# A change to a kernel

A Trainium2 kernel in raw Bass. Each change is traced through the code before it is run; then its result is given, and at the end why.

## The inputs

The reference program's inputs, by name, type and shape:

~~~text
dense_ctx: float32 [1024, 16]
ids: int32 [1024, 39]
tbl_0: float32 [125000, 16]
tbl_1: float32 [1000, 16]
tbl_2: float32 [1250, 16]
tbl_3: float32 [12500, 16]
tbl_4: float32 [1000, 16]
tbl_5: float32 [12500, 16]
tbl_6: float32 [125000, 16]
tbl_7: float32 [1000, 16]
tbl_8: float32 [125000, 16]
tbl_9: float32 [125000, 16]
tbl_10: float32 [12500, 16]
tbl_11: float32 [12500, 16]
tbl_12: float32 [1000, 16]
tbl_13: float32 [125000, 16]
tbl_14: float32 [1250, 16]
tbl_15: float32 [1250, 16]
tbl_16: float32 [12500, 16]
tbl_17: float32 [125000, 16]
tbl_18: float32 [125000, 16]
tbl_19: float32 [1250, 16]
tbl_20: float32 [1000, 16]
tbl_21: float32 [12500, 16]
tbl_22: float32 [125000, 16]
tbl_23: float32 [1250, 16]
tbl_24: float32 [12500, 16]
tbl_25: float32 [125000, 16]
tbl_26: float32 [12500, 16]
tbl_27: float32 [1000, 16]
tbl_28: float32 [1000, 16]
tbl_29: float32 [125000, 16]
tbl_30: float32 [1250, 16]
tbl_31: float32 [12500, 16]
tbl_32: float32 [125000, 16]
tbl_33: float32 [1250, 16]
tbl_34: float32 [1250, 16]
tbl_35: float32 [12500, 16]
tbl_36: float32 [1250, 16]
tbl_37: float32 [1250, 16]
tbl_38: float32 [125000, 16]
W_top1: float32 [272, 512]
b_top1: float32 [512]
W_top2: float32 [512, 256]
b_top2: float32 [256]
W_top3: float32 [256, 1]
L0_rec_W0: float32 [1521, 128]
L0_rec_W1: float32 [2496, 128]
L0_rec_W2: float32 [2496, 128]
L0_rec_b0: float32 [128]
L0_rec_b1: float32 [128]
L0_rec_b2: float32 [128]
~~~

## The kernel

This version passes the check below. Lines that stand in the diff are not repeated here, as marked.

~~~python
from contextlib import ExitStack
import concourse.bass as bass
from concourse import mybir
F32 = mybir.dt.float32
I32 = mybir.dt.int32
U32 = mybir.dt.uint32
ALU = mybir.AluOpType
ACT = mybir.ActivationFunctionType
AX = mybir.AxisListType
P = 128
B, F, D, L = 1024, 39, 16, 128
H = L // 2
NB = B // P
HD = D // 2
N = HD * P
BK = 512
NBK = N // BK
NST = 2 * NB
K = 3
SH = (F + 1) // 2
T0 = -(-SH // K)
# ... lines 22 to 40 stand in the diff
    w0_rows = nc.dram_tensor("w0_rows", [XR, F, L], F32, kind="Internal").ap()
    with ExitStack() as ctx:
        def sb(name, shape, dt=F32):
# ... lines 44 to 136 stand in the diff
            sp.dma_start(w0_cols[:, 0:F, :], w0v).then_inc(w0_copied, 16)
# ... lines 138 to 143 stand in the diff
                sp.dma_start(bias1[0:H, :], b1v[H:L, :]).then_inc(small_loaded, 16)
                sp.dma_start(bias1[H:L, :], b1v[0:H, :]).then_inc(small_loaded, 16)
                sp.dma_start(bias2[:, :], b2.rearrange("(l o) -> l o", o=1)).then_inc(small_loaded, 16)
# ... lines 147 to 323 stand in the diff
                    act.wait_ge(top_done, g + 1)
                    relu(hid1[:, m, n * BK:(n + 1) * BK], ps[g // 2][:, (g % 2) * BK:(g % 2 + 1) * BK],
                         bt1[:, m:m + 1], top_read)
                    g += 1
            for n in range(NBK):
                for m in range(M2 // P):
                    act.wait_ge(top_done, g + 1)
                    relu(hid2[:, m, n * BK:(n + 1) * BK], ps[(g % 8) // 2][:, (g % 2) * BK:(g % 2 + 1) * BK],
                         bt2[:, m:m + 1], top_read)
                    g += 1
            for n in range(NBK):
                act.wait_ge(top_done, g + 1)
                nc.scalar.activation(y[:, n * BK:(n + 1) * BK], ps[(g % 8) // 2][0:1, (g % 2) * BK:(g % 2 + 1) * BK],
                                     ACT.Copy).then_inc(top_read, 1)
# ... lines 338 to 406 stand in the diff
                        mm = nc.tensor.matmul(bank(g), w[:, m * P:(m + 1) * P], v[:, n * BK:(n + 1) * BK],
                                              start=(q == 0), stop=(q == len(parts) - 1))
                    mm.then_inc(top_done, 1)
                    g += 1
            for n in range(NBK):
                pe.wait_ge(top_read, (n + 1) * (M1 // P))
                for m in range(M2 // P):
                    if g - 8 >= (n + 1) * (M1 // P):
                        pe.wait_ge(top_read, g - 7)
                    for q in range(M1 // P):
                        mm = nc.tensor.matmul(bank(g), wt2[:, q, m * P:(m + 1) * P], hid1[:, q, n * BK:(n + 1) * BK],
                                              start=(q == 0), stop=(q == M1 // P - 1))
                    mm.then_inc(top_done, 1)
                    g += 1
            for n in range(NBK):
                pe.wait_ge(top_read, NBK * M1 // P + (n + 1) * (M2 // P))
                for q in range(M2 // P):
                    mm = nc.tensor.matmul(bank(g)[0:1, :], wt3[:, q:q + 1], hid2[:, q, n * BK:(n + 1) * BK],
                                          start=(q == 0), stop=(q == M2 // P - 1))
                mm.then_inc(top_done, 1)
                g += 1
_TBL = [f"tbl_{f}" for f in range(F)]
_INS = (["dense_ctx", "ids"] + _TBL + ["W_top1", "b_top1", "W_top2", "b_top2", "W_top3"]
        + ["L0_rec_W0", "L0_rec_W1", "L0_rec_W2", "L0_rec_b0", "L0_rec_b1", "L0_rec_b2"])
def kernel(**inputs):
    import numpy as _np
    import concourse.bacc as _bacc
    from concourse import mybir as _mybir
    from concourse.bass_utils import run_bass_kernel_spmd as _run
    nc = _bacc.Bacc("TRN2", target_bir_lowering=False, num_devices=1)
    arrays, aps = {}, {}
    for name in _INS:
        a = _np.ascontiguousarray(inputs[name])
        arrays[f"in_{name}_dram"] = a
        aps[name] = nc.dram_tensor(f"in_{name}_dram", a.shape, _mybir.dt.from_np(a.dtype), kind="ExternalInput").ap()
    out = nc.dram_tensor("out_0_dram", (B, 1), F32, kind="ExternalOutput").ap()
    args = [aps["dense_ctx"], aps["ids"], [aps[n] for n in _TBL]] + [aps[n] for n in _INS[2 + F:]]
    cin_tower(nc, *args, out)
    r = _run(nc, [arrays], core_ids=[0])
    return r.results[0]["out_0_dram"]
~~~

## The check

Each version is built for the chip and then run in the instruction-level simulator with its race detector on. The run must end, and the outputs must be finite and agree with the reference within bounds. A version can fail by a data race, a semaphore race, a deadlock, NaN or inf, wrong values, a read of memory that it has not written, or a refusal by the build. The simulator fills memory that was never written with NaN and refuses most reads of bytes that still belong to an earlier tile. The race detector takes semaphore waits and drains, with what follows from them, as order. Queue order serves between TensorE's matmuls and transposes, except in the row-tile case below; on another engine it does not order a compute instruction's write after an earlier compute instruction's read, whatever the distance. It also counts as data races, when nothing orders them, two engines on one PSUM bank and 32-partition quadrant, reads included; two matmuls from different row tiles of one tiling mode into one bank and quadrant; and two Pool instructions in which different Q7 cores both read or both write the same 16 partitions, the cores being counted from each operand's start partition. A wait on an engine's compute instruction covers its earlier compute instructions. Most reads of SBUF or PSUM bytes last written under another tensor's name are refused, padding included.

## Change 1, to the kernel above

~~~diff
--- before.py
+++ after.py
@@ -22,19 +22,59 @@
 R0 = K * F
 XR = F + T0 * K - 1
 T1 = -(-F // 2)
-RING = 5
 DN = 16
 M1, M2 = 512, 256
-HEAD = T0 + T1
+F32R = mybir.dt.float32r
+KINDS0 = "FDFFDFF"
+KINDS1 = "".join("G" if t % 2 == 0 else "D" if t % 6 == 3 else "F" for t in range(T1))
+KINDS = {0: KINDS0, 1: KINDS1, 2: KINDS1}
 ROUND = T0 + 2 * T1
 PAIR = 2 * ROUND
+HEAD = T0 + T1
+ROUND_KINDS = KINDS[0] + KINDS[2] + KINDS[1]
+HEAD_KINDS = KINDS[0] + KINDS[1]
+PAIR_KINDS = ROUND_KINDS + ROUND_KINDS
+LAST_KINDS = ROUND_KINDS + KINDS[2]
+RING = 4
+SPLIT_RING = 3
+XS_RING = 3
+LAG_SUB = 2
+LAG_READ = 3
+def kind(kinds, i):
+    return kinds[i] if i >= 0 else HEAD_KINDS[i + HEAD]
+def splits(kinds, i, which="DG"):
+    if i >= 0:
+        return sum(k in which for k in kinds[:i + 1])
+    return -sum(k in which for k in HEAD_KINDS[i + 1 + HEAD:])
+def total(which, j):
+    return sum(k in which for k in HEAD_KINDS) + j * sum(k in which for k in PAIR_KINDS)
 def slot(i):
     return i % RING if i >= 0 else (PAIR + i) % RING
+def split_slot(kinds, i):
+    n = splits(kinds, i) - 1
+    return n % SPLIT_RING if n >= 0 else (splits(PAIR_KINDS, PAIR - 1) + n) % SPLIT_RING
 def before(i):
     m = i - 1
     while slot(m) != slot(i):
         m -= 1
     return m
+def split_before(kinds, i):
+    m = i - 1
+    while m >= -HEAD and (kind(kinds, m) == "F" or split_slot(kinds, m) != split_slot(kinds, i)):
+        m -= 1
+    return m if m >= -HEAD else None
+def start(j):
+    return HEAD + PAIR * j
+def rows1(t):
+    return P if 2 * t + 1 < F else H
+def which_tile(kinds, i):
+    if i < 0:
+        i += HEAD
+        return (0, i) if i < T0 else (1, i - T0)
+    if kinds is LAST_KINDS and i >= ROUND:
+        return 2, i - ROUND
+    i %= ROUND
+    return (0, i) if i < T0 else (2, i - T0) if i < T0 + T1 else (1, i - T0 - T1)
 def cin_tower(nc, dense, ids, tables, w_top1, b_top1, w_top2, b_top2, w_top3, w0, w1, w2, b0, b1, b2, out):
     xT = nc.dram_tensor("xT", [NB, 2, XR, N], F32, kind="Internal").ap()
     w0_cols = nc.dram_tensor("w0_cols", [F, XR, L], F32, kind="Internal").ap()
@@ -44,93 +84,144 @@
             return ctx.enter_context(nc.sbuf_tensor(name, shape, dt))
         def sem(name):
             return ctx.enter_context(nc.semaphore(name))
-        ps = [ctx.enter_context(nc.psum_tensor(n, [P, N], F32)) for n in ("cur0", "cur1", "cur2", "spare")]
-        cur0, cur1, cur2, spare = ps
+        curA, curB, h1, h2 = [ctx.enter_context(nc.psum_tensor(n, [P, N], F32)) for n in ("curA", "curB", "h1", "h2")]
         ident = sb("ident", [P, P])
         idx = sb("idx", [P, F], I32)
         emb = sb("emb", [P, F * D])
-        xc = sb("xc", [F, 2, N])
+        dn = sb("dn", [P, NB, DN])
+        xc = sb("xc", [F, N])
         xk = sb("xk", [R0, N])
-        xs = sb("xs", [R0, T0, N])
+        xs = sb("xs", [R0, XS_RING, N])
         xr = sb("xr", [P, T1, N])
         z = sb("z", [P, RING, N])
-        h1 = sb("h1", [P, N])
-        h2 = sb("h2", [P, N])
+        zh = sb("zh", [P, SPLIT_RING, N], F32R)
+        zl = sb("zl", [P, SPLIT_RING, N], F32R)
         direct = sb("direct", [P, N])
         last = sb("last", [P, N])
-        w0s = sb("w0s", [P, T0, L])
-        w1s = sb("w1s", [P, T1, L])
-        w2s = sb("w2s", [P, T1, L])
+        zA = sb("zA", [P, B])
+        zB = sb("zB", [P, B])
+        sumA = sb("sumA", [P, P])
+        sumB = sb("sumB", [P, P])
         bias0 = sb("bias0", [P, 1])
         bias1 = sb("bias1", [P, 1])
         bias2 = sb("bias2", [P, 1])
-        zA = sb("zA", [P, B])
-        zB = sb("zB", [P, B])
-        zC = sb("zC", [DN, B])
-        sumA = sb("sumA", [P, P])
-        sumB = sb("sumB", [P, P])
-        w0t = z[:, 0, 0:T0 * L].rearrange("p (t l) -> p t l", t=T0)
-        dn = z[:, 1, 0:NB * DN].rearrange("p (j c) -> p j c", j=NB)
+        bt1 = sb("bt1", [P, M1 // P])
+        bt2 = sb("bt2", [P, M2 // P])
+        wt3 = sb("wt3", [P, M2 // P])
+        wf = {n: sb(f"wf{n}", [P, KINDS[n].count("F"), L]) for n in KINDS}
+        wh = {n: sb(f"wh{n}", [P, len(KINDS[n]) - KINDS[n].count("F"), L], F32R) for n in KINDS}
+        wl = {n: sb(f"wl{n}", [P, len(KINDS[n]) - KINDS[n].count("F"), L], F32R) for n in KINDS}
+        def full_at(n, t):
+            return KINDS[n][:t].count("F")
+        def split_at(n, t):
+            return t - full_at(n, t)
+        per = N // L
+        stage = {0: xr[:, 0:1, :].rearrange("p a (t l) -> p (a t) l", l=L)[:, 0:T0, :],
+                 1: xr[:, 2:2 + -(-T1 // per), :].rearrange("p a (t l) -> p (a t) l", l=L)[:, 0:T1, :],
+                 2: xr[:, 5:5 + -(-T1 // per), :].rearrange("p a (t l) -> p (a t) l", l=L)[:, 0:T1, :]}
+        w0t = xr[:, 1:2, :].rearrange("p a (t l) -> p (a t) l", l=L)[:, 0:T0, :]
+        emb1 = zB[:, 0:F * D]
         hid1 = xr[:, 0:M1 // P, :]
         hid2 = xr[:, 4:4 + M2 // P, :]
         y = xr[0:1, 6, :]
-        wA = sb("wA", [P, M1])
-        wB = sb("wB", [P, M1])
-        wC = sb("wC", [DN, M1])
-        wt2 = sb("wt2", [P, M1 // P, M2])
-        wt3 = sb("wt3", [P, M2 // P])
-        bt1 = sb("bt1", [P, M1 // P])
-        bt2 = sb("bt2", [P, M2 // P])
+        wA = xr[:, 7, 0:M1]
+        wB = xr[:, 7, M1:2 * M1]
+        wC = xr[0:DN, 8, 0:M1]
+        wt2 = xr[:, 9, :].rearrange("p (k n) -> p k n", n=M2)
+        zC = xr[0:DN, 10, :]
+        TOP_SLOTS = 11
         ident_zeroed = sem("ident_zeroed")
         ident_ready = sem("ident_ready")
         idx_loaded = sem("idx_loaded")
         gathered = sem("gathered")
+        emb_copied = sem("emb_copied")
         small_loaded = sem("small_loaded")
         weights_loaded = sem("weights_loaded")
         w0_copied = sem("w0_copied")
         w0_zeroed = sem("w0_zeroed")
         w0_loaded = sem("w0_loaded")
-        w0_ready = sem("w0_ready")
+        w0_summed = sem("w0_summed")
+        w_hi = sem("w_hi")
+        w_lo = sem("w_lo")
         transposed = sem("transposed")
         xc_copied = sem("xc_copied")
-        xT_written = sem("xT_written")
-        xs_loaded = sem("xs_loaded")
+        xT_written = [sem(f"xT_written{h}") for h in range(2)]
+        xk_loaded = sem("xk_loaded")
+        xs_loaded = [sem(f"xs_loaded{r}") for r in range(XS_RING)]
         xr_loaded = [sem(f"xr_loaded{q}") for q in range(T1 // 2)]
         z_ready = sem("z_ready")
+        hi_ready = sem("hi_ready")
+        lo_dve = sem("lo_dve")
+        lo_pool = sem("lo_pool")
         z_used = sem("z_used")
-        evac0 = sem("evac0")
-        evac1 = sem("evac1")
-        evac2 = sem("evac2")
+        read0 = sem("read0")
+        read1 = sem("read1")
+        read2 = sem("read2")
         sum_done = sem("sum_done")
         add_done = sem("add_done")
+        top_loaded = sem("top_loaded")
         dense_turned = sem("dense_turned")
         dense_copied = sem("dense_copied")
         top_done = sem("top_done")
         top_read = sem("top_read")
         out_written = sem("out_written")
         block = ctx.enter_context(nc.Block())
-        def first_tile(j):
-            return HEAD + PAIR * j
         @block.gpsimd
         def _(pool):
+            def load_ids(b):
+                pool.dma_start(idx[:, :], ids[bass.ds(b * P, P), :]).then_inc(idx_loaded, 16)
+            def gather(f, to):
+                nc.gpsimd.indirect_dma_start(
+                    out=to[:, f * D:(f + 1) * D], out_offset=None, in_=tables[f],
+                    in_offset=bass.IndirectOffsetOnAxis(ap=idx[:, f:f + 1].bitcast(U32), axis=0),
+                ).then_inc(gathered, 16)
+            def subtract(kinds, j, i):
+                if kind(kinds, i) == "G":
+                    r = rows1(which_tile(kinds, i)[1])
+                    q = split_slot(kinds, i)
+                    pool.wait_ge(hi_ready, total("DG", j) + splits(kinds, i))
+                    nc.gpsimd.tensor_tensor(zl[0:r, q, :], z[0:r, slot(i), :], zh[0:r, q, :],
+                                            ALU.subtract).then_inc(lo_pool, 1)
+            load_ids(0)
             nc.gpsimd.memset(ident[:], 1.0).then_inc(ident_zeroed, 1)
+            pool.wait_ge(idx_loaded, 16)
+            for f in range(F):
+                gather(f, emb)
             pool.wait_ge(ident_zeroed, 1)
             nc.gpsimd.affine_select(out=ident[:], in_=ident[:], compare_op=ALU.is_equal, fill=0.0, base=0,
                                     pattern=[[-1, P]], channel_multiplier=1).then_inc(ident_ready, 1)
-            def gather(j):
-                pool.dma_start(idx[:, :], ids[bass.ds(j * P, P), :]).then_inc(idx_loaded, 16)
-                pool.wait_ge(idx_loaded, 16 * (j + 1))
-                pool.nop(nofuse=True)
-                for f in range(F):
-                    nc.gpsimd.indirect_dma_start(
-                        out=emb[:, f * D:(f + 1) * D], out_offset=None, in_=tables[f],
-                        in_offset=bass.IndirectOffsetOnAxis(ap=idx[:, f:f + 1].bitcast(U32), axis=0),
-                    ).then_inc(gathered, 16)
-            gather(0)
-            with pool.Fori(1, NB) as j:
-                pool.wait_ge(gathered, 16 * F * j)
-                pool.wait_ge(transposed, 4 * j)
-                gather(j)
+            pool.wait_ge(gathered, 16 * F)
+            load_ids(1)
+            pool.wait_ge(idx_loaded, 32)
+            f = 0
+            while f < F - T1:
+                gather(f, emb1)
+                f += 1
+            for i in range(-HEAD, 0):
+                if i >= -T1:
+                    gather(f, emb1)
+                    f += 1
+                subtract(PAIR_KINDS, 0, i)
+            def turn(kinds, j, gathers):
+                f = 0
+                first, step = 22, (PAIR - 26) / F
+                for i in range(len(kinds)):
+                    subtract(kinds, j, i)
+                    if gathers and i == first:
+                        pool.wait_ge(gathered, 16 * F * (j + 2))
+                        pool.wait_ge(transposed, 4 * (j + 2))
+                        load_ids(j + 2)
+                    if gathers and i == first + 1:
+                        pool.wait_ge(idx_loaded, 16 * (j + 3))
+                        pool.nop(nofuse=True)
+                    while gathers and f < F and i >= first + 1 + f * step:
+                        gather(f, emb)
+                        f += 1
+                assert not gathers or f == F
+            with pool.Fori(0, NB - 2) as j:
+                turn(PAIR_KINDS, j, True)
+            turn(PAIR_KINDS, NB - 2, False)
+            turn(LAST_KINDS, NB - 1, False)
         @block.sync
         def _(sp):
             w0v = w0.rearrange("(f g) l -> f g l", f=F)
@@ -138,6 +229,13 @@
             sp.dma_start(w0_cols[:, F:XR, :], w0v[:, 0:XR - F, :]).then_inc(w0_copied, 16)
             sp.dma_start(w0_rows[0:F, :, :], w0v).then_inc(w0_copied, 16)
             sp.dma_start(w0_rows[F:XR, :, :], w0v[0:XR - F, :, :]).then_inc(w0_copied, 16)
+            full = P * (T1 - 1)
+            for w, n, cols in ((w1, 1, ((0, H, H), (H, 0, H))), (w2, 2, ((0, 0, L),))):
+                for to, fr, m in cols:
+                    sp.dma_start(stage[n][:, 0:T1 - 1, to:to + m],
+                                 w[0:full, fr:fr + m].rearrange("(t p) l -> p t l", p=P)).then_inc(weights_loaded, 16)
+                    sp.dma_start(stage[n][0:H, T1 - 1, to:to + m],
+                                 w[full:full + H, fr:fr + m]).then_inc(weights_loaded, 16)
             with nc.allow_non_contiguous_dma(reason="a few small columns"):
                 sp.dma_start(bias0[:, :], b0.rearrange("(l o) -> l o", o=1)).then_inc(small_loaded, 16)
                 b1v = b1.rearrange("(l o) -> l o", o=1)
@@ -147,177 +245,244 @@
                 sp.dma_start(bt1[:, :], b_top1.rearrange("(m p) -> p m", p=P)).then_inc(small_loaded, 16)
                 sp.dma_start(bt2[:, :], b_top2.rearrange("(m p) -> p m", p=P)).then_inc(small_loaded, 16)
                 sp.dma_start(wt3[:, :], w_top3.rearrange("(m p) o -> p (m o)", p=P)).then_inc(small_loaded, 16)
-                sp.dma_start(dn, dense.rearrange("(j p) c -> p j c", p=P)).then_inc(small_loaded, 16)
+                sp.dma_start(dn[:, :, :], dense.rearrange("(j p) c -> p j c", p=P)).then_inc(small_loaded, 16)
             sp.wait_ge(w0_copied, 64)
-            sp.wait_ge(w0_zeroed, 2)
+            sp.wait_ge(w0_zeroed, 1)
             for t in range(T0):
                 for k in range(K):
                     s = K * t + k
                     if s < SH:
                         cols = bass.AP(w0_cols.tensor, s * L, [[(XR + 1) * L, F], [1, L]])
-                        sp.dma_start(w0s[k:R0:K, t, :], cols).then_inc(w0_loaded, 16)
+                        sp.dma_start(stage[0][k:R0:K, t, :], cols).then_inc(w0_loaded, 16)
                     if 0 < s < SH:
                         rows = bass.AP(w0_rows.tensor, s * F * L, [[(F + 1) * L, F], [1, L]])
                         sp.dma_start(w0t[k:R0:K, t, :], rows).then_inc(w0_loaded, 16)
-            full = P * (T1 - 1)
-            for w, ws, cols in ((w1, w1s, ((0, H, H), (H, 0, H))), (w2, w2s, ((0, 0, L),))):
-                for to, fr, n in cols:
-                    sp.dma_start(ws[:, 0:T1 - 1, to:to + n],
-                                 w[0:full, fr:fr + n].rearrange("(t p) l -> p t l", p=P)).then_inc(weights_loaded, 16)
-                    sp.dma_start(ws[0:H, T1 - 1, to:to + n],
-                                 w[full:full + H, fr:fr + n]).then_inc(weights_loaded, 16)
-            def load_xs(j, half):
+            def load_xk(b, half):
                 for k in range(K):
-                    src = bass.AP(xT.tensor, (2 * j + half) * XR * N + k * N, [[N, F], [K * N, T0], [1, N]])
-                    sp.dma_start(xs[k:R0:K, :, :], src).then_inc(xs_loaded, 16)
-                    src = bass.AP(xT.tensor, (2 * j + half) * XR * N, [[N, F], [1, N]])
-                    sp.dma_start(xk[k:R0:K, :], src).then_inc(xs_loaded, 16)
-            def load_xr(q, j, half):
+                    src = bass.AP(xT.tensor, (2 * b + half) * XR * N, [[N, F], [1, N]])
+                    sp.dma_start(xk[k:R0:K, :], src).then_inc(xk_loaded, 16)
+            def load_xs(t, b, half):
+                for k in range(K):
+                    src = bass.AP(xT.tensor, ((2 * b + half) * XR + K * t + k) * N, [[N, F], [1, N]])
+                    sp.dma_start(xs[k:R0:K, t % XS_RING, :], src).then_inc(xs_loaded[t % XS_RING], 16)
+            def load_xr(q, b, half):
                 for par in range(2):
                     n = 2 if 4 * q + 2 + par < F else 1
-                    src = bass.AP(xT.tensor, (2 * j + half) * XR * N + (4 * q + par) * N,
-                                  [[0, H], [2 * N, n], [1, N]])
+                    src = bass.AP(xT.tensor, ((2 * b + half) * XR + 4 * q + par) * N, [[0, H], [2 * N, n], [1, N]])
                     sp.dma_start(xr[par * H:par * H + H, 2 * q:2 * q + n, :], src).then_inc(xr_loaded[q], 16)
-            def round_loads(s, base, j_next, half_next):
-                sp.wait_ge(xT_written, 32 * (j_next + 1))
-                sp.wait_ge(z_ready, base - T1)
-                load_xs(j_next, half_next)
+            def first_xs(b, half):
+                load_xk(b, half)
+                for t in range(XS_RING):
+                    load_xs(t, b, half)
+            def round_loads(s, j, i, b, half, b2, half2):
+                for t in range(XS_RING, T0):
+                    sp.wait_ge(z_ready, start(j) + i + t - XS_RING + 1)
+                    load_xs(t, b, half)
                 for q in range(T1 // 2):
-                    sp.wait_ge(z_ready, base + T0 + 2 * q + 2)
-                    load_xr(q, j_next, half_next)
-            sp.wait_ge(xT_written, 32)
-            load_xs(0, 0)
-            for q in range(T1 // 2):
+                    sp.wait_ge(z_ready, start(j) + i + T0 + 2 * q + 2)
+                    load_xr(q, b, half)
+                if b2 is not None:
+                    sp.wait_ge(xT_written[half2], 32 * (b2 + 1))
+                    first_xs(b2, half2)
+            sp.wait_ge(xT_written[0], 32)
+            first_xs(0, 0)
+            sp.wait_ge(w_lo, sum(len(k) - k.count("F") for k in KINDS.values()))
+            sp.wait_ge(w_hi, sum(len(k) for k in KINDS.values()))
+            for t in range(XS_RING, T0):
+                sp.wait_ge(z_ready, t - XS_RING + 1)
+                load_xs(t, 0, 0)
+                load_xr(t - XS_RING, 0, 0)
+            for q in range(T0 - XS_RING, T1 // 2):
                 load_xr(q, 0, 0)
-            sp.dma_start(wA[0:H, :], w_top1[H:2 * H, :]).then_inc(small_loaded, 16)
-            sp.dma_start(wA[H:P, :], w_top1[0:H, :]).then_inc(small_loaded, 16)
-            sp.dma_start(wB[:, :], w_top1[P:2 * P, :]).then_inc(small_loaded, 16)
-            sp.dma_start(wC[:, :], w_top1[2 * P:2 * P + DN, :]).then_inc(small_loaded, 16)
-            sp.dma_start(wt2[:, :, :], w_top2.rearrange("(k p) n -> p k n", p=P)).then_inc(small_loaded, 16)
+            sp.wait_ge(z_ready, T0)
+            sp.wait_ge(xT_written[1], 32)
+            first_xs(0, 1)
             with sp.Fori(0, NB - 1) as j:
-                round_loads(2 * j, first_tile(j), j, 1)
-                round_loads(2 * j + 1, first_tile(j) + ROUND, j + 1, 0)
-            round_loads(NST - 2, first_tile(NB - 1), NB - 1, 1)
+                round_loads(2 * j, j, 0, j, 1, j + 1, 0)
+                round_loads(2 * j + 1, j, ROUND, j + 1, 0, j + 1, 1)
+            round_loads(NST - 2, NB - 1, 0, NB - 1, 1, None, None)
+            sp.wait_ge(z_ready, start(NB - 1) + ROUND + TOP_SLOTS)
+            sp.dma_start(wA[0:H, :], w_top1[H:2 * H, :]).then_inc(top_loaded, 16)
+            sp.dma_start(wA[H:P, :], w_top1[0:H, :]).then_inc(top_loaded, 16)
+            sp.dma_start(wB[:, :], w_top1[P:2 * P, :]).then_inc(top_loaded, 16)
+            sp.dma_start(wC[:, :], w_top1[2 * P:2 * P + DN, :]).then_inc(top_loaded, 16)
+            sp.dma_start(wt2[:, :, :], w_top2.rearrange("(k p) n -> p k n", p=P)).then_inc(top_loaded, 16)
             sp.wait_ge(top_read, 14)
             sp.dma_start(out.rearrange("b o -> o b"), y).then_inc(out_written, 16)
             sp.wait_ge(out_written, 16)
         @block.vector
         def _(dve):
-            nc.vector.memset(w0s[:], 0.0).then_inc(w0_zeroed, 1)
-            nc.vector.memset(w0t, 0.0).then_inc(w0_zeroed, 1)
+            nc.vector.memset(xr[:, 0:2, :], 0.0).then_inc(w0_zeroed, 1)
+            def weight_lo(n, t, m):
+                dve.wait_ge(w_hi, m + 1)
+                dst, q = wl[n], split_at(n, t)
+                nc.vector.tensor_tensor(dst[:, q, :], stage[n][:, t, :], wh[n][:, q, :], ALU.subtract).then_inc(w_lo, 1)
             dve.wait_ge(w0_loaded, 16 * (2 * SH - 1))
-            nc.vector.tensor_tensor(w0s[:], w0s[:], w0t, ALU.add).then_inc(w0_ready, 1)
-            def product(base, i, a, b, rows):
-                dve.wait_ge(z_used, base + before(i) + 1)
-                nc.vector.tensor_tensor(z[0:rows, slot(i), :], a, b, ALU.mult).then_inc(z_ready, 1)
-            def layer0(base, i, s, half):
-                dve.wait_ge(xs_loaded, 32 * K * (s + 1))
-                for t in range(T0):
-                    product(base, i + t, xk[:, :], xs[:, t, :], R0)
-            def layer12(base, i, s, h):
-                for t in range(T1):
-                    if t % 2 == 0:
+            nc.vector.tensor_tensor(stage[0], stage[0], w0t, ALU.add).then_inc(w0_summed, 1)
+            m = 0
+            for n in (1, 2, 0):
+                for t in range(len(KINDS[n])):
+                    if KINDS[n][t] != "F":
+                        weight_lo(n, t, m)
+                    m += 1
+            def product(kinds, j, i, s):
+                n, t = which_tile(kinds, i)
+                m = before(i)
+                if m >= -HEAD and kind(kinds, m) == "G":
+                    dve.wait_ge(lo_pool, total("G", j) + splits(kinds, m, "G"))
+                if m >= -HEAD and kind(kinds, m) == "D":
+                    dve.wait_ge(lo_dve, total("D", j) + splits(kinds, m, "D"))
+                if m >= -HEAD and kind(kinds, m) == "F":
+                    dve.wait_ge(z_used, start(j) + m + 1)
+                if n == 0:
+                    if t == 0:
+                        dve.wait_ge(xk_loaded, 16 * K * (s + 1))
+                    r, loads = t % XS_RING, len(range(t % XS_RING, T0, XS_RING))
+                    dve.wait_ge(xs_loaded[r], 16 * K * (loads * s + t // XS_RING + 1))
+                    nc.vector.tensor_tensor(z[0:R0, slot(i), :], xk[:, :], xs[:, r, :], ALU.mult).then_inc(z_ready, 1)
+                else:
+                    if t == 0 and n == 1:
+                        dve.wait_ge(read0, 3 * (s + 1))
+                    if t == 0 and n == 2:
+                        dve.wait_ge(read1, 3 * (s + 1))
+                    if t % 2 == 0 and n == 1:
                         dve.wait_ge(xr_loaded[t // 2], 32 * (s + 1))
-                    rows = P if 2 * t + 1 < F else H
-                    product(base, i + t, xr[0:rows, t, :], h[0:rows, :], rows)
-            def sum_d(src, s, half, j, which, total, part):
-                dst = total[:, bass.ds(j * P, P)]
+                    r, h = rows1(t), h1 if n == 1 else h2
+                    nc.vector.tensor_tensor(z[0:r, slot(i), :], xr[0:r, t, :], h[0:r, :], ALU.mult).then_inc(z_ready, 1)
+            def subtract(kinds, j, i):
+                if i >= -HEAD and kind(kinds, i) == "D":
+                    n, t = which_tile(kinds, i)
+                    r = R0 if n == 0 else rows1(t)
+                    q = split_slot(kinds, i)
+                    dve.wait_ge(hi_ready, total("DG", j) + splits(kinds, i))
+                    nc.vector.tensor_tensor(zl[0:r, q, :], z[0:r, slot(i), :], zh[0:r, q, :],
+                                            ALU.subtract).then_inc(lo_dve, 1)
+            def sum_d(src, s, half, b, which, total_, part):
+                dst = total_[:, bass.ds(b * P, P)]
                 nc.vector.tensor_reduce(part[:] if half else dst, src[:].rearrange("p (d b) -> p b d", d=HD),
                                         AX.X, ALU.add).then_inc(sum_done, 1)
                 if half:
                     dve.wait_ge(sum_done, 2 * s + 1 + which)
                     nc.vector.tensor_tensor(dst, dst, part[:], ALU.add).then_inc(add_done, 1)
-            def round_(s, base, i, j, half):
-                layer0(base, i, s + 1, 1 - half)
-                dve.wait_ge(evac1, 3 * (s + 1))
-                sum_d(direct, s, half, j, 0, zA, sumA)
-                layer12(base, i + T0, s, h2)
-                dve.wait_ge(evac0, 3 * (s + 2))
-                for t in range(T1):
-                    if t == 8:
-                        dve.wait_ge(evac2, s + 1)
-                        sum_d(last, s, half, j, 1, zB, sumB)
-                    if t % 2 == 0:
-                        dve.wait_ge(xr_loaded[t // 2], 32 * (s + 2))
-                    rows = P if 2 * t + 1 < F else H
-                    product(base, i + T0 + T1 + t, xr[0:rows, t, :], h1[0:rows, :], rows)
-            dve.wait_ge(dense_turned, 1)
-            dve.wait_ge(w0_ready, 1)
-            dve.wait_ge(xs_loaded, 32 * K)
-            for t in range(HEAD):
-                if t == T0:
-                    dve.wait_ge(evac0, 3)
-                if t >= RING:
-                    dve.wait_ge(z_used, HEAD + before(t - HEAD) + 1)
-                if t < T0:
-                    nc.vector.tensor_tensor(z[0:R0, slot(t - HEAD), :], xk[:, :], xs[:, t, :],
-                                            ALU.mult).then_inc(z_ready, 1)
-                else:
-                    u = t - T0
-                    if u % 2 == 0:
-                        dve.wait_ge(xr_loaded[u // 2], 32)
-                    rows = P if 2 * u + 1 < F else H
-                    nc.vector.tensor_tensor(z[0:rows, slot(t - HEAD), :], xr[0:rows, u, :], h1[0:rows, :],
-                                            ALU.mult).then_inc(z_ready, 1)
+            def round_(kinds, s, j, i0, b, half):
+                for u in range(ROUND):
+                    i = i0 + u
+                    if u == T0:
+                        dve.wait_ge(read1, 3 * (s + 1))
+                        sum_d(direct, s, half, b, 0, zA, sumA)
+                    if u == T0 + T1 + 8:
+                        dve.wait_ge(read2, s + 1)
+                        sum_d(last, s, half, b, 1, zB, sumB)
+                    product(kinds, j, i, s if T0 <= u < T0 + T1 else s + 1)
+                    subtract(kinds, j, i - LAG_SUB)
+            for i in range(-HEAD, 0):
+                product(PAIR_KINDS, 0, i, 0)
+                subtract(PAIR_KINDS, 0, i - LAG_SUB)
             with dve.Fori(0, NB - 1) as j:
-                round_(2 * j, first_tile(j), 0, j, 0)
-                round_(2 * j + 1, first_tile(j), ROUND, j, 1)
-            base = first_tile(NB - 1)
-            round_(NST - 2, base, 0, NB - 1, 0)
-            dve.wait_ge(evac1, 3 * NST)
+                round_(PAIR_KINDS, 2 * j, j, 0, j, 0)
+                round_(PAIR_KINDS, 2 * j + 1, j, ROUND, j, 1)
+            round_(LAST_KINDS, NST - 2, NB - 1, 0, NB - 1, 0)
+            for i in range(ROUND, ROUND + T1 + LAG_SUB):
+                if i < ROUND + T1:
+                    product(LAST_KINDS, NB - 1, i, NST - 1)
+                subtract(LAST_KINDS, NB - 1, i - LAG_SUB)
+            dve.wait_ge(read1, 3 * NST)
             sum_d(direct, NST - 1, 1, NB - 1, 0, zA, sumA)
-            layer12(base, ROUND, NST - 1, h2)
-            dve.wait_ge(evac2, NST)
+            dve.wait_ge(read2, NST)
             sum_d(last, NST - 1, 1, NB - 1, 1, zB, sumB)
         @block.scalar
         def _(act):
-            def copy_xc(j):
-                if j is not 0:
-                    act.wait_ge(xT_written, 32 * j)
-                for r in range(4):
-                    act.wait_ge(transposed, 4 * j + r + 1)
-                    nc.scalar.activation(xc[:, r // 2, (r % 2) * BK:(r % 2 + 1) * BK],
-                                         spare[0:F, (r % 2) * BK:(r % 2 + 1) * BK], ACT.Copy).then_inc(xc_copied, 1)
-                act.wait_ge(xc_copied, 4 * (j + 1))
-                to = [xT[bass.ds(j, 1), :, 0:F, :], xT[bass.ds(j, 1), :, F:XR, :]]
-                act.dma_start(to[0].rearrange("o h f c -> (o f) h c"), xc[:, :, :]).then_inc(xT_written, 16)
-                act.dma_start(to[1].rearrange("o h f c -> (o f) h c"),
-                              xc[0:XR - F, :, :]).then_inc(xT_written, 16)
+            def weight_hi(n, t):
+                if KINDS[n][t] == "F":
+                    dst = wf[n][:, full_at(n, t), :]
+                else:
+                    dst = wh[n][:, split_at(n, t), :]
+                r = P if n == 0 else rows1(t)
+                nc.scalar.activation(dst[0:r, :], stage[n][0:r, t, :], ACT.Copy).then_inc(w_hi, 1)
+            act.wait_ge(weights_loaded, 16 * 6)
+            for n in (1, 2, 0):
+                if n == 0:
+                    act.wait_ge(w0_summed, 1)
+                for t in range(len(KINDS[n])):
+                    weight_hi(n, t)
+            def hi(kinds, j, i):
+                if kind(kinds, i) != "F":
+                    n, t = which_tile(kinds, i)
+                    r = R0 if n == 0 else rows1(t)
+                    act.wait_ge(z_ready, start(j) + i + 1)
+                    m = split_before(kinds, i)
+                    if m is not None:
+                        act.wait_ge(z_used, start(j) + m + 1)
+                    nc.scalar.activation(zh[0:r, split_slot(kinds, i), :], z[0:r, slot(i), :],
+                                         ACT.Copy).then_inc(hi_ready, 1)
+            def copy_xc(b, half, cur):
+                if half == 1:
+                    act.wait_ge(xT_written[0], 32 * (b + 1))
+                elif b is not 0:
+                    act.wait_ge(xT_written[1], 32 * b)
+                for r in range(2):
+                    act.wait_ge(transposed, 4 * b + 2 * half + r + 1)
+                    nc.scalar.activation(xc[:, r * BK:(r + 1) * BK], cur[0:F, r * BK:(r + 1) * BK],
+                                         ACT.Copy).then_inc(xc_copied, 1)
+                act.wait_ge(xc_copied, 4 * b + 2 * half + 2)
+                to = xT[bass.ds(b, 1), half, :, :].rearrange("o f c -> (o f) c")
+                act.dma_start(to[0:F, :], xc[:, :]).then_inc(xT_written[half], 16)
+                act.dma_start(to[F:XR, :], xc[0:XR - F, :]).then_inc(xT_written[half], 16)
             def relu(dst, src, bias, done):
                 nc.scalar.activation(dst, src, ACT.Relu, bias=bias).then_inc(done, 1)
-            def read0(s, base_done):
-                act.wait_ge(z_used, base_done)
-                relu(h1[0:H, :], cur0[0:H, :], bias0[0:H, :], evac0)
-                relu(h1[H:P, :], cur0[0:H, :], bias0[0:H, :], evac0)
+            def take0(s, cur):
+                relu(h1[0:H, :], cur[0:H, :], bias0[0:H, :], read0)
+                relu(h1[H:P, :], cur[0:H, :], bias0[0:H, :], read0)
                 if s is not 0:
                     act.wait_ge(sum_done, 2 * s - 1)
-                relu(direct[H:P, :], cur0[H:P, :], bias0[H:P, :], evac0)
-            def read1(base_done):
-                act.wait_ge(z_used, base_done)
-                relu(h2[0:H, :], cur1[H:P, :], bias1[H:P, :], evac1)
-                relu(h2[H:P, :], cur1[H:P, :], bias1[H:P, :], evac1)
-                relu(direct[0:H, :], cur1[0:H, :], bias1[0:H, :], evac1)
-            def read2(base_done):
-                act.wait_ge(z_used, base_done)
-                relu(last[:, :], cur2[:, :], bias2[:, :], evac2)
-            act.wait_ge(dense_turned, 1)
-            nc.scalar.activation(zC[:, :], spare[0:DN, :], ACT.Copy).then_inc(dense_copied, 1)
-            copy_xc(0)
+                relu(direct[H:P, :], cur[H:P, :], bias0[H:P, :], read0)
+            def take1(cur):
+                relu(h2[0:H, :], cur[H:P, :], bias1[H:P, :], read1)
+                relu(h2[H:P, :], cur[H:P, :], bias1[H:P, :], read1)
+                relu(direct[0:H, :], cur[0:H, :], bias1[0:H, :], read1)
+            def take2(cur):
+                relu(last[:, :], cur[:, :], bias2[:, :], read2)
+            copy_xc(0, 0, curA)
+            copy_xc(0, 1, curB)
             act.wait_ge(small_loaded, 16 * 8)
-            read0(0, T0)
-            read1(HEAD)
-            def round_(s, base, copy_next):
-                read0(s + 1, base + T0)
-                if copy_next is not None:
-                    copy_xc(copy_next)
-                read2(base + T0 + T1)
-                read1(base + ROUND)
+            for i in range(-HEAD, 0):
+                hi(PAIR_KINDS, 0, i)
+                if i == -T1 - 1:
+                    act.wait_ge(z_used, T0)
+                    take0(0, curA)
+            act.wait_ge(gathered, 2 * 16 * F)
+            act.wait_ge(transposed, 4)
+            nc.scalar.activation(emb[:, :], emb1, ACT.Copy).then_inc(emb_copied, 1)
+            def round_(kinds, s, j, i0, cur, other, b_next):
+                for u in range(ROUND):
+                    i = i0 + u
+                    hi(kinds, j, i)
+                    if u == LAG_READ - 1:
+                        act.wait_ge(z_used, start(j) + i0)
+                        take1(other)
+                    if u == T0 - 1 + LAG_READ:
+                        act.wait_ge(z_used, start(j) + i0 + T0)
+                        take0(s + 1, cur)
+                    if b_next is not None and u in (T0 + 7, T0 + 13):
+                        copy_xc(b_next, int(u == T0 + 13), cur)
+                    if u == T0 + T1 - 1 + LAG_READ:
+                        act.wait_ge(z_used, start(j) + i0 + T0 + T1)
+                        take2(other)
             with act.Fori(0, NB - 1) as j:
-                round_(2 * j, first_tile(j), j + 1)
-                round_(2 * j + 1, first_tile(j) + ROUND, None)
-            round_(NST - 2, first_tile(NB - 1), None)
-            read2(first_tile(NB - 1) + ROUND + T1)
-            act.wait_ge(small_loaded, 16 * 13)
+                round_(PAIR_KINDS, 2 * j, j, 0, curA, curB, j + 1)
+                round_(PAIR_KINDS, 2 * j + 1, j, ROUND, curB, curA, None)
+            j = NB - 1
+            round_(LAST_KINDS, NST - 2, j, 0, curA, curB, None)
+            act.wait_ge(z_used, start(j) + ROUND)
+            take1(curA)
+            for i in range(ROUND, ROUND + T1):
+                hi(LAST_KINDS, j, i)
+                if i == ROUND + 16:
+                    act.wait_ge(dense_turned, 1)
+                    nc.scalar.activation(zC, h1[0:DN, :], ACT.Copy).then_inc(dense_copied, 1)
+            act.wait_ge(z_used, start(j) + ROUND + T1)
+            take2(curB)
+            ps = (h1, curA, h2, curB)
             g = 0
             for n in range(NBK):
                 for m in range(M1 // P):
@@ -338,69 +503,93 @@
                 g += 1
         @block.tensor
         def _(pe):
-            def transposes(j):
-                pe.wait_ge(gathered, 16 * F * (j + 1))
-                pe.nop(nofuse=True)
+            def transposes(half, cur):
                 ev = emb[:, :].rearrange("p (f d) -> p f d", d=D)
-                for r in range(4):
-                    if r >= 2:
-                        pe.wait_ge(xc_copied, 4 * j + r - 1)
+                for r in range(2):
+                    for c in range(4):
+                        mm = nc.tensor.transpose(cur[0:F, r * BK + c * P:r * BK + (c + 1) * P],
+                                                 ev[:, :, HD * half + 4 * r + c], ident[:, :])
+                    mm.then_inc(transposed, 1)
+            def contract(kinds, j, i, cur, tiles):
+                n, t = which_tile(kinds, i)
+                r = R0 if n == 0 else rows1(t)
+                first, stop = t == 0, t == tiles - 1
+                def passes(w, v, start_, stop_):
+                    for b in range(NBK):
+                        mm = nc.tensor.matmul(cur[:, b * BK:(b + 1) * BK], w[0:r, :], v[0:r, b * BK:(b + 1) * BK],
+                                              start=start_, stop=stop_)
+                    return mm
+                if kind(kinds, i) == "F":
+                    pe.wait_ge(z_ready, start(j) + i + 1)
+                    mm = passes(wf[n][:, full_at(n, t), :], z[:, slot(i), :], first, stop)
+                else:
+                    q, w = split_slot(kinds, i), split_at(n, t)
+                    pe.wait_ge(hi_ready, total("DG", j) + splits(kinds, i))
+                    passes(wl[n][:, w, :], zh[:, q, :], first, False)
+                    passes(wh[n][:, w, :], zh[:, q, :], False, False)
+                    lo = lo_dve if kind(kinds, i) == "D" else lo_pool
+                    pe.wait_ge(lo, total(kind(kinds, i), j) + splits(kinds, i, kind(kinds, i)))
+                    mm = passes(wh[n][:, w, :], zl[:, q, :], False, stop)
+                mm.then_inc(z_used, 1)
+            pe.wait_ge(ident_ready, 1)
+            pe.wait_ge(gathered, 16 * F)
+            transposes(0, curA)
+            transposes(1, curB)
+            pe.wait_ge(w_hi, sum(len(k) for k in KINDS.values()))
+            pe.wait_ge(w_lo, sum(len(k) - k.count("F") for k in KINDS.values()))
+            pe.wait_ge(xc_copied, 4)
+            for i in range(-HEAD, 0):
+                if i < -T1:
+                    contract(PAIR_KINDS, 0, i, curA, T0)
+                else:
+                    contract(PAIR_KINDS, 0, i, curB, T1)
+            def round_(kinds, s, j, i0, cur, other, b_next):
+                if s is not 0:
+                    pe.wait_ge(read2, s)
+                for u in range(T0):
+                    contract(kinds, j, i0 + u, cur, T0)
+                pe.wait_ge(read1, 3 * (s + 1))
+                for u in range(T0, T0 + T1):
+                    contract(kinds, j, i0 + u, other, T1)
+                    if b_next is not None and u == T0 + 4:
+                        pe.wait_ge(read0, 3 * (s + 2))
+                        pe.wait_ge(emb_copied, 1)
+                        pe.wait_ge(gathered, 16 * F * (b_next + 1))
                         pe.nop(nofuse=True)
-                    for c in range(4):
-                        d = 4 * r + c
-                        src = ev[:, :, d]
-                        mm = nc.tensor.transpose(spare[0:F, (r % 2) * BK + c * P:(r % 2) * BK + (c + 1) * P],
-                                                 src, ident[:, :])
-                    mm.then_inc(transposed, 1)
-            def contract(cur, w, base, i, tiles, rows_of):
-                for t in range(tiles):
-                    pe.wait_ge(z_ready, base + i + t + 1)
-                    r = rows_of(t)
-                    for b in range(NBK):
-                        mm = nc.tensor.matmul(cur[:, b * BK:(b + 1) * BK], w[0:r, t, :],
-                                              z[0:r, slot(i + t), b * BK:(b + 1) * BK],
-                                              start=(t == 0), stop=(t == tiles - 1))
-                    mm.then_inc(z_used, 1)
-            def rows0(t):
-                return R0
-            def rows12(t):
-                return P if 2 * t + 1 < F else H
-            pe.wait_ge(ident_ready, 1)
-            pe.wait_ge(small_loaded, 16 * 8)
-            for c in range(NB):
-                mm = nc.tensor.transpose(spare[0:DN, c * P:(c + 1) * P], dn[:, c, :], ident[:, :])
-            mm.then_inc(dense_turned, 1)
-            pe.wait_ge(dense_copied, 1)
-            transposes(0)
-            pe.wait_ge(w0_ready, 1)
-            contract(cur0, w0s, HEAD, -HEAD, T0, rows0)
-            pe.wait_ge(weights_loaded, 16 * 6)
-            contract(cur1, w1s, HEAD, -T1, T1, rows12)
-            def round_(s, base, i, copy_next):
-                pe.wait_ge(evac0, 3 * (s + 1))
-                contract(cur0, w0s, base, i, T0, rows0)
-                if copy_next is not None:
-                    transposes(copy_next)
-                if s is not 0:
-                    pe.wait_ge(evac2, s)
-                contract(cur2, w2s, base, i + T0, T1, rows12)
-                pe.wait_ge(evac1, 3 * (s + 1))
-                contract(cur1, w1s, base, i + T0 + T1, T1, rows12)
+                        transposes(0, cur)
+                    if b_next is not None and u == T0 + 10:
+                        pe.wait_ge(xc_copied, 4 * b_next + 2)
+                        pe.nop(nofuse=True)
+                        transposes(1, cur)
+                pe.wait_ge(read0, 3 * (s + 2))
+                if b_next is not None:
+                    pe.wait_ge(xc_copied, 4 * b_next + 4)
+                for u in range(T0 + T1, ROUND):
+                    contract(kinds, j, i0 + u, cur, T1)
             with pe.Fori(0, NB - 1) as j:
-                round_(2 * j, first_tile(j), 0, j + 1)
-                round_(2 * j + 1, first_tile(j), ROUND, None)
-            round_(NST - 2, first_tile(NB - 1), 0, None)
-            pe.wait_ge(evac2, NST - 1)
-            contract(cur2, w2s, first_tile(NB - 1), ROUND, T1, rows12)
-            pe.wait_ge(small_loaded, 16 * 13)
-            pe.wait_ge(evac0, 3 * NST)
-            pe.wait_ge(evac1, 3 * NST)
-            pe.wait_ge(evac2, NST)
-            pe.wait_ge(add_done, 2 * NB)
-            g = 0
+                round_(PAIR_KINDS, 2 * j, j, 0, curA, curB, j + 1)
+                round_(PAIR_KINDS, 2 * j + 1, j, ROUND, curB, curA, None)
+            j = NB - 1
+            round_(LAST_KINDS, NST - 2, j, 0, curA, curB, None)
+            pe.wait_ge(read2, NST - 1)
+            for i in range(ROUND, ROUND + T1):
+                contract(LAST_KINDS, j, i, curB, T1)
+                if i == ROUND + 13:
+                    for c in range(NB):
+                        mm = nc.tensor.transpose(h1[0:DN, c * P:(c + 1) * P], dn[:, c, :], ident[:, :])
+                    mm.then_inc(dense_turned, 1)
+            ps = (h1, curA, h2, curB)
             def bank(g):
                 return ps[(g % 8) // 2][:, (g % 2) * BK:(g % 2 + 1) * BK]
+            pe.wait_ge(top_loaded, 16 * 5)
+            pe.wait_ge(dense_copied, 1)
+            pe.wait_ge(read1, 3 * NST)
+            pe.wait_ge(add_done, 2 * NB - 2)
+            g = 0
             for n in range(NBK):
+                if n == 1:
+                    pe.wait_ge(read2, NST)
+                    pe.wait_ge(add_done, 2 * NB)
                 for m in range(M1 // P):
                     parts = ((wA, zA), (wB, zB), (wC, zC))
                     for q, (w, v) in enumerate(parts):
~~~

### Trace

1. The hunks, in order.
   - Constants: F32R, kind strings, RING 5 to 4, SPLIT_RING 3, XS_RING 3, and the index helpers.
   - Buffers: PSUM becomes curA, curB, h1, h2. New are zh, zl, wf, wh, wl. Stages, the top weights wA, wB, wC and wt2, and zC move into `xr`, and emb1 into zB.
   - Semaphores: hi_ready, lo_dve, lo_pool, read0..2, w_hi, w_lo, split xT_written and xs_loaded, emb_copied, top_loaded.
   - Pool: gathers spread out, plus the G subtractions.
   - SP: weights staged, xs in a ring.
   - DVE: weight lows, products, D subtractions.
   - ACT: weight highs, hi copies, takes.
   - PE: three-pass split tiles, transposes into cur.

2. Numbers: T0=7, R0=117, T1=20, ROUND=47, PAIR=94, HEAD=27, XR=59, NST=16. KINDS1 has ten G (even t), three D (3, 9, 15) and seven F. KINDS0 has two D. A pair holds 56 splits.

3. Space. PSUM is 4 x 4 KiB = 16 KiB, exactly full. SBUF per partition: ident, idx, emb, dn 3,676; xc and xk 8,192; xs 12,288; xr 81,920; z 16,384; zh and zl 24,576; direct and last 8,192; zA and zB 8,192; sums 1,024; small columns 44; wf 9,728; wh and wl 28,672. The total is 202,888, against about 208 KiB. It fits.

4. Does the z ring jump at the pair seam? 94 % 4 = 2, so slot(-2)=0 and slot(-1)=1, giving before(0)=-2, before(1)=-1, before(2)=-4, before(3)=-3. A D tile at distance 2 would deadlock, since its subtraction is issued after product(m+2). Tile -2 is KINDS1[18]=G and -1 is F, so neither is D. Elsewhere the distance is 4, and the subtraction comes after product(m+2), before product(m+4).

5. Is a z slot overwritten under a reader? After F, `dve.wait_ge(z_used, start(j) + m + 1)` covers PE. After G or D the lo wait covers the subtraction, which itself waited `hi_ready`; PE never reads z there. Counts: splits(-4,"G") is -1 because only t=18 follows, so total("G",j)-1 is right.

6. Split ring: 56 % 3 = 2, so n=-1 is slot 1, n=-2 slot 0, n=-3 slot 2. hi(1) has n=0 and waits for tile -4; hi(4) has n=1 and waits for tile -2. Each wait is on z_used, which follows all three passes and their lo wait. zl is written only after hi_ready of the same tile, so PE has left that slot whether Pool or DVE writes.

7. Head staging. stage[0] uses xr slot 0 (896 columns), w0t slot 1, stage[1] slots 2 to 4, stage[2] slots 5 to 7. The memset covers only slots 0 and 1. w0 DMAs number 20+19=39, matching 2*SH-1; weights_loaded has 4+2=6. w_hi totals 47 and w_lo 28, and SP waits for both before `load_xr`. Tile 19 is staged for 64 rows only; it is F and is copied with rows1(19)=64. Every `weight_lo` reads a tile with full rows.

8. xs ring. r=0 gets t=0,3,6 (three loads), the others two; the wait is 48*(loads*s + t//3 + 1). Load t=3 waits for product 0, and t=6 for product 3. In `round_loads` the next stage's `first_xs` follows the wait on all layer 2 products, so xk and slots 0..2 are free and no two loads on one semaphore overlap. The highest row is 18+2+38=58, below 59.

9. PSUM roles. The head puts layer0(0) in A and layer1(0) in B.
   - Round 0: layer0(1) into A follows take0(0), because layer 1's products waited read0 >= 3. Layer2(0) into B waits read1 >= 3, and layer1(1) into A waits read0 >= 6.
   - Round 1: layer0(2) into B waits read2 >= 1, layer2(1) into A read1 >= 6, layer1(2) into B read0 >= 9.
   - Round 14 leaves layer1(15) in A, and the final layer2(15) into B waits read2 >= 15.
   - The takes read `other`, `cur`, `other` accordingly.

10. h1 and h2 are now PSUM, with ACT writing and DVE reading. The Trainium skill's PSUM page makes two engines in one bank and quadrant a collision, reads included. take0(s+1) writes h1 after z_used of layer0(s+1), whose products follow every h1 read of layer1(s). take1(s) writes h2 after layer1(s), whose products follow layer2(s-1). DVE's next reads wait read0 3*(s+1) or read1 3*(s+1). Each product has one PSUM input only, which is legal. Pool touches only SBUF.

11. Transposes in pair 0. After tile 11 PE waits read0 and emb_copied, then writes cur. ACT copies after hi(14), and PE waits xc_copied after tile 17 before half 1, which ACT copies after hi(20). PE waits for 4*b_next+4 before layer 1. Can this cycle? take0 comes after hi(9) and needs z_used of tile 6 and DVE's sum of direct at u=7; tile 4's subtraction is issued after product(6). PE's tile 17 needs hi(17), issued after the half 0 copy, which PE has already enabled. No cycle appears.

12. Pool at i=22 waits transposed 4(j+2), given after PE's tile 17, and the subtractions behind it are not needed for that. The last gather is due at 23+38*1.744=89.3, inside 94. The head gathers 19+20=39 into emb1. ACT copies emb1 after 2*16*F and transposed 4. DVE's first write of zB[:,0:128] follows read2 >= 1, later on ACT than that copy. idx is reloaded only after the gathers complete.

13. direct, last and sums. take0(s+1) waits sum_done 2s+1, which is direct(s). DVE's sum at u=7 needs take1, issued at u=2. The sum of `last` at u=35 needs take2 after hi(29), whose products precede it. The next take2 follows later products. sumA's reuse is separated by waits that chain back through z_ready.

14. Removed small_loaded waits on PE: dn and wt3. ACT waits `small_loaded, 16 * 8` (eight DMAs) before any hi, and PE waits hi_ready, so the order follows.

15. Top. SP waits for product t=10 before filling slots 7 to 9. zC in slot 10 is written after hi(ROUND+16), which had z_ready for t=16. PE's dense transposes into h1 follow layer1(15)'s reads. For n=0 the banks are h1 and curA: dense_copied and read1 48 cover them, and add_done 14 covers batches 0 to 6 where 0 to 3 are read. For n=1, h2 and curB, read2 16 and add_done 16 close it. ACT's ps order agrees with PE's.

16. Values. F tiles use wf with z; split tiles add wl*zh, wh*zh and wh*zl, dropping only lo*lo. start is set on the first pass of tile 0 and stop on the last pass. How float32r copies round is not something the Trainium skill says. If they did not round, precision would fall, and that is the open risk, beside a builder rule on float32r.

17. Weighing: no race, cycle or unwritten read was found. The riskiest new access is ACT writing h1 in PSUM beside DVE's reads, closed by `act.wait_ge(z_used, start(j) + i0 + T0)`. The forecast is a pass, with float32r precision as the residual doubt.

Verdict before the run: it passes the check (chance of passing: 82 in 100).

### Result

The version passed the check.

## Why change 1 passed

A near version failed with a data race:

~~~text
RaceCondition: Single-core race (core 0)
WRITE(z) without proper synchronization with prior op READ(z) which is DVE instruction #35, but this WRITE is only synchronized with DVE instructions through #33.
Prior Instruction I-1600 : DVE TensorTensor wait:S[hi_ready]>=1 out=[dt.float32r@zl_set+2048:[[3072, 117], [1, 1024]]] in=[dt.float32@z_set:[[4096, 117], [1, 1024]], dt.float32r@zh_set+2048:[[3072, 117], [1, 1024]]] op=AluOpType.subtract  update:S[lo_dve]++1
[cut]
~~~

From that version to this one:

~~~diff
--- before.py
+++ after.py
@@ -331,4 +331,6 @@
                 if m >= -HEAD and kind(kinds, m) == "G":
                     dve.wait_ge(lo_pool, total("G", j) + splits(kinds, m, "G"))
+                if m >= -HEAD and kind(kinds, m) == "D":
+                    dve.wait_ge(lo_dve, total("D", j) + splits(kinds, m, "D"))
                 if m >= -HEAD and kind(kinds, m) == "F":
                     dve.wait_ge(z_used, start(j) + m + 1)
@@ -446,5 +448,5 @@
             for i in range(-HEAD, 0):
                 hi(PAIR_KINDS, 0, i)
-                if i == -T1 - 1 + LAG_READ:
+                if i == -T1 - 1:
                     act.wait_ge(z_used, T0)
                     take0(0, curA)
@@ -472,9 +474,8 @@
             j = NB - 1
             round_(LAST_KINDS, NST - 2, j, 0, curA, curB, None)
+            act.wait_ge(z_used, start(j) + ROUND)
+            take1(curA)
             for i in range(ROUND, ROUND + T1):
                 hi(LAST_KINDS, j, i)
-                if i == ROUND - 1 + LAG_READ:
-                    act.wait_ge(z_used, start(j) + ROUND)
-                    take1(curA)
                 if i == ROUND + 16:
                     act.wait_ge(dense_turned, 1)
~~~

The weak place is reuse of a `z` slot after a D tile. PE does not read `z` for such a tile; DVE's own `subtract` does, and DVE's product four tiles later overwrites the slot. The passing version has `dve.wait_ge(lo_dve, total("D", j) + splits(kinds, m, "D"))`.

The near version lacked it. Its message names a subtraction with `hi_ready` >= 1, reading `z` at offset 0 and writing `zl` at 2048. That is tile -26: 15-14 = 1, z slot 68 % 4 = 0, split slot 41 % 3 = 2. The unordered write is likely product(-22), slot 72 % 4 = 0. The rule comes from the check's text and the message: queue order does not order a DVE write after an earlier read. The skill pages measure only a stale read after a write on DVE and call its queue strict FIFO, so harm on a chip from this pair is doubtful (not run).

The same difference moves two ACT takes. With `-T1 - 1 + LAG_READ`, hi(-20), a G tile, would wait for product(-20), which waits `read0` >= 3 from a take queued behind it. In the tail hi(ROUND) would wait likewise for `read1` 48. Both are deadlocks by tracing, not run. Now each take stands before those hi copies.

The trace in hindsight. Step 5 decided it: "After G or D the lo wait covers the subtraction", which is the line the near version lacked. Step 4 adds that a D tile's subtraction is issued before the overwriting product. The trace did not walk ACT's order at the head and tail, where take0(0) must precede hi(-20) and take1 must precede hi(ROUND); step 11 tested for a cycle only inside pair 0. The pass settles step 16's doubts for the build and simulator only: the float32r operands were accepted and the values stayed in bounds.

To carry over. When a ring slot gains a second reader on the writer's own DVE queue, check that a wait or an explicit drain, or what follows from them, orders the next write after that reader. When reads are delayed behind copies on ACT, check the first and last stage for a copy that needs the delayed read.
